# A change to a kernel

A Trainium2 kernel in Tile for eight cores. Each change is traced through the code before it is run; then its result is given, and at the end why.

## The inputs

From the reference program:

~~~python
kernel_name = 'mk_early_fusion_d1_tok_img2048_r4_8fb439'
~~~

The reference program's inputs, by name, type and shape, before any split over the cores:

~~~text
x: bfloat16 [8, 256, 64, 2]
txt: bfloat16 [8, 77, 512]
L0_tok_log_dt: bfloat16 [256]
L0_tok_B_ri: bfloat16 [256, 64, 2]
L0_tok_inv_A_real: bfloat16 [256, 64]
L0_tok_A_imag: bfloat16 [256, 64]
L0_attn_w_qkv: bfloat16 [512, 1536]
L0_attn_w_out: bfloat16 [512, 512]
L0_attn_decay_param: bfloat16 [16]
L0_ffn_w1: bfloat16 [2048, 512]
L0_ffn_b1: bfloat16 [2048]
L0_ffn_gamma: bfloat16 [2048]
L0_ffn_beta: bfloat16 [2048]
L0_ffn_w2: bfloat16 [512, 2048]
L0_ffn_b2: bfloat16 [512]
~~~

## The kernel

This version passes the check below.

~~~python
from concourse import mybir
from concourse.masks import make_identity
ALL = ("core_a", "core_b", "hbm")
F32 = mybir.dt.float32
BF = mybir.dt.bfloat16
H16 = mybir.dt.float16
ACT = mybir.ActivationFunctionType
OP = mybir.AluOpType
AX = mybir.AxisListType
ENG = mybir.EngineType
GROUPS = [list(range(8))]
LN2 = 0.6931471805599453
TILES = ((0, 128), (128, 128), (256, 77))
def input_shard_spec():
    return {
        "x": (None, ALL, None, None),
        "txt": (ALL, None, None),
        "L0_tok_log_dt": (ALL,),
        "L0_tok_B_ri": (ALL, None, None),
        "L0_tok_inv_A_real": (ALL, None),
        "L0_tok_A_imag": (ALL, None),
        "L0_ffn_w1": (ALL, None),
        "L0_ffn_w2": (None, ALL),
    }
def bc(ap, axis, n):
    v = ap.unsqueeze(axis)
    shape = list(v.shape)
    shape[axis] = n
    return v.broadcast_to(shape)
def kernel(tc, ins, outs):
    nc = tc.nc
    with tc.manual_schedule(engines={ENG.PE, ENG.Activation, ENG.DVE, ENG.SP}):
        body(tc, nc, ins, outs[0])
def body(tc, nc, ins, out):
    V, S, P, T = nc.vector, nc.scalar, nc.gpsimd, nc.tensor
    sb_cm = tc.sbuf_pool(name="sb", bufs=1)
    sb = sb_cm.__enter__()
    ps_cm = tc.psum_pool(name="ps", bufs=2)
    ps = ps_cm.__enter__()
    def bank(tag, shape, dt=F32, name="b"):
        return ps.tile(shape, dt, name=name, tag=tag, bufs=1 if tag in "oj" else 2)
    fp_cm = tc.sbuf_pool(name="fp", bufs=1)
    fp = fp_cm.__enter__()
    s1_cm = tc.sbuf_pool(name="s1", bufs=1)
    s1 = s1_cm.__enter__()
    pA = s1.tile([16, 2, 64], BF, name="pA")
    pL = s1.tile([16, 2], BF, name="pL")
    pI = s1.tile([16, 2, 64], BF, name="pI")
    pB = s1.tile([16, 2, 64, 2], BF, name="pB")
    xin = s1.tile([128, 2, 64, 2], BF, name="xin")
    S.dma_start(out=pL[:], in_=ins["L0_tok_log_dt"].rearrange("(h g) -> h g", g=2))
    nc.sync.dma_start(out=pA[:], in_=ins["L0_tok_inv_A_real"].rearrange("(h g) n -> h g n", g=2))
    S.dma_start(out=pI[:], in_=ins["L0_tok_A_imag"].rearrange("(h g) n -> h g n", g=2))
    nc.sync.dma_start(out=pB[:], in_=ins["L0_tok_B_ri"].rearrange("(h g) n r -> h g n r", g=2))
    nc.sync.dma_start(out=xin[:], in_=ins["x"].rearrange("c (h g) n r -> (c h) g n r", g=2))
    w1n = s1.tile([128, 2, 512], BF, name="w1n")
    w2n = s1.tile([128, 4, 256], BF, name="w2n")
    nc.sync.dma_start(out=w1n[:], in_=ins["L0_ffn_w1"].rearrange("(a p) d -> p a d", p=128))
    nc.sync.dma_start(out=w2n[:], in_=ins["L0_ffn_w2"].rearrange("(a p) f -> p a f", p=128))
    txn = s1.tile([77, 512], BF, name="txn")
    nc.sync.dma_start(out=txn[:], in_=ins["txt"].rearrange("b t d -> (b t) d"))
    decr = s1.tile([1, 16], BF, name="decr")
    nc.sync.dma_start(out=decr[:], in_=ins["L0_attn_decay_param"][:].unsqueeze(0))
    wq = sb.tile([128, 4, 1536], BF, name="wq")
    def load_wq(i):
        return nc.sync.dma_start(out=wq[:, i, :], in_=ins["L0_attn_w_qkv"][128 * i:128 * (i + 1), :])
    load_wq(0)
    load_wq(1)
    b1r = sb.tile([128, 2048], BF, name="b1r")
    b2b = sb.tile([128, 512], BF, name="b2b")
    gam = sb.tile([128, 2048], BF, name="gam")
    bet = sb.tile([128, 2048], BF, name="bet")
    wo = sb.tile([128, 4, 512], BF, name="wo")
    S.preload_act_table_set("natural_log_exp_and_others")
    idb = sb.tile([128, 128], BF, name="idb")
    make_identity(nc, idb[:])
    nln2 = s1.tile([128, 1], F32, name="nln2")
    P.memset(nln2[:], -LN2)
    Z = s1.tile([128, 2, 8, 2, 16], F32, name="Z")
    P.memset(Z[:, 0, 0], 1.0)
    P.memset(Z[:, 1, 0], 0.0)
    onesF = s1.tile([128, 128], F32, name="onesF")
    P.memset(onesF[:], 1.0)
    epst = sb.tile([128, 1], F32, name="epst")
    P.memset(epst[:], 1e-5)
    r1536 = sb.tile([128, 1], F32, name="r1536")
    P.memset(r1536[:], 1536.0)
    m1536 = sb.tile([128, 1], F32, name="m1536")
    P.memset(m1536[:], -1536.0)
    mhalf = sb.tile([128, 1], F32, name="mhalf")
    P.memset(mhalf[:], -0.5)
    idh = sb.tile([128, 128], H16, name="idh")
    P.tensor_copy(idh[:], idb[:])
    ndel = s1.tile([128, 130], F32, name="ndel")
    P.iota(ndel[:], pattern=[[-1, 130]], base=0, channel_multiplier=1, allow_small_or_imprecise_dtypes=True)
    P.tensor_scalar(ndel[:], ndel[:], 0.0, 1.0, op0=OP.min, op1=OP.mult)
    shm = sb.tile([128, 128], BF, name="shm")
    P.memset(shm[:], 0.0)
    P.memset(shm[0:1, 127:128], 1.0)
    onesD = sb.tile([128, 128], BF, name="onesD")
    P.memset(onesD[:], 1.0 / 512.0)
    ones1 = sb.tile([1, 128], BF, name="ones1")
    P.memset(ones1[:], 1.0)
    V.memset(b1r[:], 0.0)
    W = s1.tile([128, 2, 2, 8, 8, 16], BF, name="W")
    V.memset(W[0:64, :, 1].rearrange("p r c i h -> p r (c i h)"), 0.0)
    V.memset(W[64:128, :, 0].rearrange("p r c i h -> p r (c i h)"), 0.0)
    def warm(k):
        jb = bank("j", [128, 512], name="jb")
        for _ in range(k):
            T.matmul(jb[:], idb[:], wq[:, 0, 0:512], start=True, stop=True)
    pLb = s1.tile([16, 2, 64], BF, name="pLb")
    V.tensor_copy(pLb[:], bc(pL[:], 2, 64))
    fA, fL, fI = (t_[:].rearrange("h g n -> h (g n)") for t_ in (pA, pLb, pI))
    fB = pB[:].rearrange("h g n r -> h (g n) r")
    i16 = idb[0:16, 0:16]
    pp1 = bank("a", [128, 2, 16], name="pp1")
    T.matmul(pp1[:, 0], fL, i16, start=True, stop=True)
    T.matmul(pp1[:, 1], fA, i16, start=True, stop=False)
    T.matmul(pp1[:, 1], fL, i16, start=False, stop=True)
    ed = s1.tile([128, 2, 16], F32, name="ed")
    S.activation(ed[:, 1], pp1[:, 1], ACT.Exp, bias=nln2[:])
    S.activation(ed[:, 0], pp1[:, 0], ACT.Exp)
    pp2 = bank("t", [128, 3, 16], BF, name="pp2")
    T.transpose(pp2[:, 0], fI, i16)
    T.transpose(pp2[:, 1], fB[:, :, 0], i16)
    T.transpose(pp2[:, 2], fB[:, :, 1], i16)
    xp = bank("a", [128, 2, 128], BF, name="xp")
    xv = xin[:].rearrange("p g n r -> p (g n) r")
    for r in range(2):
        T.transpose(xp[:, r, :], xv[:, :, r], idb[:])
    ab = s1.tile([128, 2, 16], F32, name="ab")
    S.copy(ab[:], pp2[:, 1:3])
    C = s1.tile([128, 2, 8, 16], F32, name="C")
    S.copy(C[:].rearrange("p r c h -> p (r c h)"), xp[:].rearrange("p r f -> p (r f)"))
    dt = ed[:, 0]
    uz = s1.tile([128, 2, 16], F32, name="uz")
    V.tensor_scalar(uz[:, 0], ed[:, 1], 1.0, None, op0=OP.add, op1=OP.bypass)
    V.scalar_tensor_tensor(uz[:, 1], pp2[:, 0], 0.5, dt, op0=OP.mult, op1=OP.mult)
    sq = s1.tile([128, 2, 16], F32, name="sq")
    V.tensor_tensor(sq[:], uz[:], uz[:], op=OP.mult)
    den = s1.tile([128, 16], F32, name="den")
    V.tensor_tensor(den[:], sq[:, 0], sq[:, 1], op=OP.add)
    V.reciprocal(den[:], den[:])
    t2 = s1.tile([128, 2, 16], F32, name="t2")
    V.scalar_tensor_tensor(t2[:], uz[:], 2.0, bc(den[:], 1, 2), op0=OP.mult, op1=OP.mult)
    V.tensor_scalar(Z[:, 0, 1, 0], t2[:, 0], -1.0, None, op0=OP.add, op1=OP.bypass)
    V.tensor_scalar(Z[:, 1, 1, 0], t2[:, 1], -1.0, None, op0=OP.mult, op1=OP.bypass)
    nsq = [0]
    def csq(o, a):
        nsq[0] += 1
        p0 = s1.tile([128, 2, 16], F32, name=f"sq{nsq[0]}")
        V.tensor_tensor(p0[:], a, a, op=OP.mult)
        V.scalar_tensor_tensor(o[:, 1], a[:, 0], 2.0, a[:, 1], op0=OP.mult, op1=OP.mult)
        V.tensor_tensor(o[:, 0], p0[:, 0], p0[:, 1], op=OP.subtract)
    def cmul(eng, o, a, b, n, m, tag, cj=False):
        p0 = s1.tile([128, 2, n, m], F32, name=f"p0{tag}")
        p1 = s1.tile([128, 2, n, m], F32, name=f"p1{tag}")
        eng.tensor_tensor(p0[:], a, bc(bc(b[:, 0], 1, n), 1, 2), op=OP.mult)
        eng.tensor_tensor(p1[:], a, bc(bc(b[:, 1], 1, n), 1, 2), op=OP.mult)
        o0, o1 = (OP.add, OP.subtract) if cj else (OP.subtract, OP.add)
        eng.tensor_tensor(o[:, 0], p0[:, 0], p1[:, 1], op=o0)
        return eng.tensor_tensor(o[:, 1], p0[:, 1], p1[:, 0], op=o1)
    td = s1.tile([128, 2, 16], F32, name="td")
    P.tensor_tensor(td[:], t2[:], bc(dt, 1, 2), op=OP.mult)
    G = s1.tile([128, 2, 1, 16], F32, name="G")
    cmul(P, G[:], td[:].unsqueeze(2), ab[:], 1, 16, "g")
    Cp = s1.tile([128, 2, 8, 16], BF, name="Cp")
    cp_i = cmul(P, Cp[:], C[:], G[:, :, 0, :], 8, 16, "c")
    asum = s1.tile([128, 2], F32, name="asum")
    junk = s1.tile([128, 1024], BF, name="junk")
    S.activation(junk[:], w1n[:].rearrange("p a d -> p (a d)"), ACT.Abs, accum_out=asum[:, 0:1])
    S.activation(junk[:], w2n[:].rearrange("p a d -> p (a d)"), ACT.Abs, accum_out=asum[:, 1:2])
    psum2 = bank("t", [128, 2], name="psum2")
    T.matmul(psum2[:], onesF[:], asum[:], start=True, stop=True)
    csum = s1.tile([128, 2], F32, name="csum")
    csum_i = S.copy(csum[:], psum2[:])
    tT = sb.tile([128, 4, 77], BF, name="tT")
    ptx = bank("t", [128, 4, 78], BF, name="ptx")
    for i in range(4):
        T.transpose(ptx[:, i, 0:77], txn[:, 128 * i:128 * i + 128], idb[0:77, 0:77])
    S.copy(tT[:], ptx[:, :, 0:77])
    sqt2 = fp.tile([128, 4, 77], BF, name="sqt2")
    S.activation(sqt2[:], tT[:], ACT.Square)
    pdec = bank("t", [128, 16], name="pdec")
    T.matmul(pdec[:], ones1[:], decr[:], start=True, stop=True)
    lnd = sb.tile([128, 16], F32, name="lnd")
    S.activation(lnd[:], pdec[:], ACT.Exp, scale=-1.0)
    call = s1.tile([128, 8, 2], F32, name="call")
    with tc.issue_after(cp_i.ins):
        with tc.collective(replica_groups=GROUPS, shared_outs=[call[:]], sems=1, stream="s") as cc:
            (recv,) = cc.sems
            inc = cc.remote_dma_broadcast_einops(call[:], csum[:], remote_sem=recv, repeat="R p f -> S p R f")
            cc.wait_inc(recv, inc, acquire=[call[:]])
            call_send = cc.last_trigger
    for k in (1, 2):
        csq(Z[:, :, 2 * k, 0], Z[:, :, k, 0])
    csq(Z[:, :, 1, 1], Z[:, :, 4, 0])
    for k in (1, 2):
        csq(Z[:, :, 2 * k, 1], Z[:, :, k, 1])
    PP = s1.tile([128, 2, 8, 16], F32, name="PP")
    csq(PP[:, :, 1], Z[:, :, 4, 1])
    Zm = Z[:].rearrange("p r b c h -> p r b (c h)")
    cmul(V, Zm[:, :, 3:4], Zm[:, :, 2:3], Zm[:, :, 1], 1, 32, "z3")
    V.tensor_scalar(lnd[:], lnd[:], 1e30, 1.0, op0=OP.min, op1=OP.add)
    Z16 = s1.tile([128, 2, 8, 2, 16], H16, name="Z16")
    Z16m = Z16[:].rearrange("p r b c h -> p r b (c h)")
    S.copy(Z16[:, :, 0:5].rearrange("p r b c h -> p r (b c h)"), Z[:, :, 0:5].rearrange("p r b c h -> p r (b c h)"))
    cmul(V, Z16m[:, :, 5:8], Zm[:, :, 1:4], Zm[:, :, 4], 3, 32, "z5")
    P16 = s1.tile([128, 2, 8, 16], H16, name="P16")
    with tc.issue_after(call_send.ins):
        pa_i = cmul(P, PP[:, :, 2:3], PP[:, :, 1:2], PP[:, :, 1], 1, 16, "pa")
    ld = load_wq(2)
    tc.add_manual_dep(ld.ins, pa_i.ins.name,
                      mybir.DependencyInfo(mybir.DependencyClass.Sync, mybir.DependencyReason.DATA),
                      reason="the small gather goes first")
    load_wq(3)
    nc.sync.dma_start(out=wo[:], in_=ins["L0_attn_w_out"].rearrange("(a p) d -> p a d", p=128))
    nc.sync.dma_start(out=b1r[0:2, :], in_=ins["L0_ffn_b1"][:].unsqueeze(0).broadcast_to([2, 2048]))
    nc.sync.dma_start(out=b2b[:], in_=ins["L0_ffn_b2"][:].unsqueeze(0).broadcast_to([128, 512]))
    nc.sync.dma_start(out=gam[:], in_=ins["L0_ffn_gamma"][:].unsqueeze(0).broadcast_to([128, 2048]))
    nc.sync.dma_start(out=bet[:], in_=ins["L0_ffn_beta"][:].unsqueeze(0).broadcast_to([128, 2048]))
    cmul(P, PP[:, :, 3:5], PP[:, :, 1:3], PP[:, :, 2], 2, 16, "pb")
    cmul(P, P16[:, :, 5:8], PP[:, :, 1:4], PP[:, :, 4], 3, 16, "pc")
    for g in range(2):
        gs = slice(64 * g, 64 * g + 64)
        for r in range(2):
            S.copy(W[gs, r, g, :, 0, :], Cp[gs, r])
    S.activation(lnd[:], lnd[:], ACT.Ln)
    MM = sb.tile([128, 16, 130], BF, name="MM")
    EE = sb.tile([128, 16, 128], BF, name="EE")
    def mexp(h0, h1):
        for h in range(h0, h1):
            S.activation(MM[:, h, :], ndel[:], ACT.Exp, scale=lnd[:, h:h + 1])
    def esh(i):
        pe_ = bank("o", [128, 4, 128], name="pe_")
        T.matmul(pe_[:], shm[:], MM[:, 4 * i:4 * i + 4, 1:129], start=True, stop=True)
        return pe_
    mexp(0, 2)
    S.copy(P16[:, :, 1:5, :], PP[:, :, 1:5, :])
    mraw = s1.tile([128, 2], F32, name="mraw")
    for j in range(2):
        S.activation(junk[:, 0:8], call[:, :, j], ACT.Identity, scale=1.0 / (2048 * 512), accum_out=mraw[:, j:j + 1])
    mexp(2, 9)
    V16 = s1.tile([128, 2, 2, 64, 16], H16, name="V16")
    vp = s1.tile([128, 4, 8, 8, 16], H16, name="vp")
    for j, (ra, rb) in enumerate(((0, 0), (1, 1), (0, 1), (1, 0))):
        V.tensor_tensor(vp[:, j], bc(Z16[:, ra, :, 1], 2, 8), bc(Z16[:, rb, :, 0], 1, 8), op=OP.mult)
    fl = "p a b h -> p (a b h)"
    for r, o_ in ((0, OP.subtract), (1, OP.add)):
        V.tensor_tensor(V16[:, r, 0].rearrange("p j h -> p (j h)"), vp[:, 2 * r].rearrange(fl),
                        vp[:, 2 * r + 1].rearrange(fl), op=o_)
        S.copy(V16[:, r, 1].rearrange("p j h -> p (j h)"), V16[:, r, 0].rearrange("p j h -> p (j h)"))
    thr = sb.tile([128, 2, 2], F32, name="thr")
    V.tensor_scalar(thr[:, 0], mraw[:], 1e-5, 0.5, op0=OP.max, op1=OP.mult)
    V.tensor_scalar(thr[:, 1], mraw[:], 1e-5, -0.5, op0=OP.max, op1=OP.mult)
    mw = sb.tile([128, 2], F32, name="mw")
    Vw = V16[:].rearrange("p r d j h -> p r (d j) h")
    asrc = s1.tile([128, 8, 4, 16, 2], BF, name="asrc")
    def wgroup(eng, h0, h1):
        hs, nh = slice(h0, h1), h1 - h0
        pr = s1.tile([128, 4, 8, 7, nh], BF, name=f"pr{h0}")
        for j, (ra, rb) in enumerate(((0, 0), (1, 1), (1, 0), (0, 1))):
            eng.tensor_tensor(pr[:, j], bc(Cp[:, ra, :, hs], 2, 7), bc(P16[:, rb, 1:8, hs], 1, 8), op=OP.mult)
        for g in range(2):
            gs = slice(64 * g, 64 * g + 64)
            eng.tensor_tensor(W[gs, 0, g, :, 1:8, hs], pr[gs, 0], pr[gs, 1], op=OP.add)
            eng.tensor_tensor(W[gs, 1, g, :, 1:8, hs], pr[gs, 2], pr[gs, 3], op=OP.subtract)
    kp = [bank("ffot"[b], [128, 4, 2, 8, 8], name=f"kp{b}") for b in range(4)]
    def wmm(b):
        for h in range(4):
            for r in range(2):
                T.matmul(kp[b][:, h].rearrange("p g c i -> p (g c i)"), Vw[:, r, :, 4 * b + h],
                         W[:, r, :, :, :, 4 * b + h].rearrange("p g c i -> p (g c i)"),
                         start=(r == 0), stop=(r == 1))
    def evac(b, par):
        gs = slice(64 * par, 64 * par + 64)
        src = kp[b][gs, :, :, :, par::2].rearrange("p h g c i -> p (h g) c i")
        return asrc[gs, :, :, 4 * b:4 * b + 4, :].rearrange("p c i h g -> p (h g) c i"), src
    wgroup(P, 12, 16)
    wgroup(V, 0, 8)
    wgroup(V, 8, 12)
    st2 = bank("a", [128, 2, 128], name="st2")
    for i in range(4):
        T.matmul(st2[:, 0, 0:77], onesD[:], tT[:, i, :], start=(i == 0), stop=(i == 3))
    for i in range(4):
        T.matmul(st2[:, 1, 0:77], onesD[:], sqt2[:, i, :], start=(i == 0), stop=(i == 3))
    sgs = [[sb.tile([128, 1024], BF, name=f"sg{j}{u}") for u in range(2)] for j in range(2)]
    wts = [sb.tile([128, 2, 512], BF, name=f"wt{j}") for j in range(2)]
    def sign(j):
        wn = (w1n, w2n)[j][:].rearrange("p a d -> p (a d)")
        V.tensor_scalar(sgs[j][0][:], wn, thr[:, 0, j:j + 1], None, op0=OP.is_gt, op1=OP.bypass)
        V.tensor_scalar(sgs[j][1][:], wn, thr[:, 1, j:j + 1], -1.0, op0=OP.is_lt, op1=OP.mult)
    def wtrans(j, hb_):
        wp = bank("f" if hb_ else "o", [128, 512], name="wp")
        for c_ in range(4):
            if j == 0:
                kd, a = 2 * hb_ + c_ // 2, c_ % 2
                off = 512 * a + 128 * kd
            else:
                off = 256 * c_ + 128 * hb_
            for u in range(2):
                T.matmul(wp[:, 128 * c_:128 * c_ + 128], sgs[j][u][:, off:off + 128], idb[:],
                         start=(u == 0), stop=(u == 1))
        return wp
    lnst = {}
    def stats_act(t, st):
        n = TILES[t][1]
        mb = fp.tile([128, n], BF, name="mb", tag="mb", bufs=2)
        S.copy(mb[:], st[:, 0, 0:n])
        ms = fp.tile([128, n], F32, name="ms", tag="ms", bufs=2)
        S.activation(ms[:], st[:, 0, 0:n], ACT.Square)
        lnst[t] = (mb, ms, st)
    def hview(t):
        return tT[:] if t == 2 else kTv[:, :, 4 * t:4 * t + 4, :]
    def like(t, ap):
        return ap if t == 2 else ap.rearrange("p i (r h) -> p i r h", r=4)
    def ln_xm(t):
        n = TILES[t][1]
        mb = lnst[t][0]
        xm = fp.tile([128, 4, n], BF, name="xm", tag="xm", bufs=2)
        mv = mb[:] if t == 2 else mb[:].rearrange("p (r h) -> p r h", r=4)
        V.tensor_tensor(like(t, xm[:]), hview(t), bc(mv, 1, 4), op=OP.subtract)
        return xm
    def ln_var(t):
        n = TILES[t][1]
        _, ms, st = lnst[t]
        va = fp.tile([128, n], F32, name="va", tag="va", bufs=2)
        V.tensor_tensor(va[:], st[:, 1, 0:n], ms[:], op=OP.subtract)
        V.tensor_scalar(va[:], va[:], 0.0, None, op0=OP.max, op1=OP.bypass)
        S.activation(va[:], va[:], ACT.Ln, bias=epst[:])
        rs = fp.tile([128, n], BF, name="rs", tag="rs", bufs=2)
        S.activation(rs[:], va[:], ACT.Exp, scale=-0.5)
        return rs
    def ln_xn(t, xm, rs):
        n = TILES[t][1]
        xn = fp.tile([128, 4, n], BF, name="xn", tag="xn", bufs=3)
        V.tensor_tensor(xn[:], xm[:], bc(rs[:], 1, 4), op=OP.mult)
        return xn
    stats_act(2, st2)
    mexp(9, 16)
    P.affine_select(out=MM[:], in_=MM[:], compare_op=OP.is_ge, fill=0.0, base=0, pattern=[[0, 16], [1, 130]],
                    channel_multiplier=-1)
    warm(28)
    wmm(0)
    wmm(1)
    wmm(3)
    wmm(2)
    for b in range(2):
        for par in range(2):
            S.copy(*evac(b, par))
    xm2 = ln_xm(2)
    rs2_ = ln_var(2)
    V.tensor_copy(*evac(3, 0))
    S.copy(*evac(3, 1))
    V.tensor_copy(*evac(2, 0))
    S.copy(*evac(2, 1))
    xn2 = ln_xn(2, xm2, rs2_)
    warm(3)
    kT = sb.tile([128, 8, 128], BF, name="kT")
    with tc.collective(replica_groups=GROUPS, shared_outs=[kT[:]], sems=1, stream="k") as cc:
        (recv,) = cc.sems
        inc = cc.remote_dma_broadcast_einops(kT[:], asrc[:].rearrange("p c i h g -> p c (i h g)"),
                                             remote_sem=recv, rearrange="R P S F -> S P R F")
        cc.wait_inc(recv, inc, acquire=[kT[:]])
        kT_send = cc.last_trigger
    kTv = kT[:].rearrange("p r (i h) -> p i r h", i=4)
    wall = []
    def wsend(j):
        al = sb.tile([128, 8, 1024], BF, name=f"wall{j}")
        with tc.issue_after(kT_send.ins):
            with tc.collective(replica_groups=GROUPS, shared_outs=[al[:]], sems=1, stream=f"w{j}") as cc:
                (recv,) = cc.sems
                inc = cc.remote_dma_broadcast_einops(al[:], wts[j][:].rearrange("p a b -> p (a b)"), remote_sem=recv,
                                                     repeat="R p f -> S p R f")
                cc.wait_inc(recv, inc, acquire=[al[:]])
        wall.append(al)
    class St:
        pass
    A, B, X = St(), St(), St()
    tl = [A, B, X]
    for t, s in enumerate(tl):
        s.t, (s.t0, s.n) = t, TILES[t]
        s.sm = {}
    X.xn = xn2
    hd = "p (h d) -> p h d"
    hK = sb.tile([128, 4, 8, 32], BF, name="hK")
    hls = []
    for n in (128, 128, 77):
        h_ = fp.tile([n, 128], BF, name=f"hl{len(hls)}")
        P.memset(h_[:], 0.0)
        hls.append(h_)
    def small(s, nm, w=1, dt_=F32):
        s.sm[nm] = fp.tile([s.n, w], dt_, name=f"{nm}{s.t}")
        return s.sm[nm][:]
    def get(s, nm):
        return s.sm[nm][:]
    def tile_(pool, s, nm, shape, bufs, dt_=BF):
        v = pool.tile(shape, dt_, name=nm, tag=nm, bufs=bufs)
        setattr(s, nm, v)
        return v
    def sqt(s):
        tile_(fp, s, "sqt", [128, 4, s.n], 2)
        V.tensor_tensor(like(s.t, s.sqt[:]), hview(s.t), hview(s.t), op=OP.mult)
    def st(s):
        s.st = bank("t", [128, 2, 128], name="st")
        hv = hview(s.t)
        for i in range(4):
            T.matmul(s.st[:, 0, 0:s.n], onesD[:], hv[:, i], start=(i == 0), stop=(i == 3))
        for i in range(4):
            T.matmul(s.st[:, 1, 0:s.n], onesD[:], s.sqt[:, i, :], start=(i == 0), stop=(i == 3))
    def mb(s):
        stats_act(s.t, s.st)
    def xm(s):
        s.xm = ln_xm(s.t)
    def va(s):
        _, ms, st_ = lnst[s.t]
        tile_(fp, s, "va_", [128, s.n], 2, F32)
        V.tensor_tensor(s.va_[:], st_[:, 1, 0:s.n], ms[:], op=OP.subtract)
        V.tensor_scalar(s.va_[:], s.va_[:], 0.0, None, op0=OP.max, op1=OP.bypass)
    def lnv(s):
        S.activation(s.va_[:], s.va_[:], ACT.Ln, bias=epst[:])
        tile_(fp, s, "rs_", [128, s.n], 2)
        S.activation(s.rs_[:], s.va_[:], ACT.Exp, scale=-0.5)
    def xn(s):
        s.xn = ln_xn(s.t, s.xm, s.rs_)
    def proj(s, j, nm, tag):
        b_ = bank(tag, [s.n, 512], name=nm)
        for i in range(4):
            T.matmul(b_[:], s.xn[:, i, :], wq[:, i, 512 * j:512 * j + 512], start=(i == 0), stop=(i == 3))
        return b_
    def kp(s):
        s.kps = proj(s, 1, "kps", "a")
    def vp(s):
        s.vps = proj(s, 2, "vps", "a")
    def qp(s):
        s.qps = proj(s, 0, "qps", "f")
    def rk(s):
        S.activation(tile_(fp, s, "rk", [s.n, 512], 2)[:], s.kps[:], ACT.Relu)
    def ek(s):
        S.activation(tile_(fp, s, "ek", [s.n, 512], 2)[:], s.kps[:], ACT.Exp)
    def rq(s):
        S.activation(tile_(fp, s, "rq", [s.n, 512], 2)[:], s.qps[:], ACT.Relu)
    def eq(s):
        S.activation(tile_(fp, s, "eq", [s.n, 512], 2)[:], s.qps[:], ACT.Exp)
    def qm(s, eng):
        if eng == "V":
            V.tensor_scalar(s.eq[:], s.eq[:], 1.0, None, op0=OP.min, op1=OP.bypass)
        else:
            P.tensor_scalar(s.eq[:], s.eq[:], 1.0, 0.0, op0=OP.min, op1=OP.max)
    def qx(s):
        tile_(fp, s, "qx", [s.n, 16, 32], 3)
        P.tensor_tensor(s.qx[:].rearrange("p h d -> p (h d)"), s.eq[:], s.rq[:], op=OP.add)
    def kk(s):
        tile_(fp, s, "kk", [s.n, 16, 2, 32], 3)
        V.scalar_tensor_tensor(s.kk[:, :, 0, :], s.ek[:].rearrange(hd, h=16), 1.0, s.rk[:].rearrange(hd, h=16),
                               op0=OP.min, op1=OP.add)
    def kv(s):
        V.tensor_tensor(s.kk[:, :, 1, :], s.kk[:, :, 0, :], s.vps[:].rearrange(hd, h=16), op=OP.mult)
    def Sm(s, hf):
        n = s.n
        if hf == 0:
            s.S = [bank("t", [n, 8, 64], name=f"S{u}") for u in range(2)]
        for h in range(8):
            T.matmul(s.S[hf][:, h, :], MM[0:n, 8 * hf + h, 0:n], s.kk[:, 8 * hf + h].rearrange("p s d -> p (s d)"),
                     start=(h == 0), stop=(s.t == 0), skip_group_check=True)
    def Em(s, hf):
        n, pv = s.n, tl[s.t - 1]
        for h in range(8):
            T.matmul(s.S[hf][:, h, :], EE[:, 8 * hf + h, 0:n], pv.S16[:, 8 * hf + h].rearrange("p s d -> p (s d)"),
                     start=False, stop=True, skip_group_check=True)
    def Sev(s, hf):
        if hf == 0:
            tile_(fp, s, "S16", [s.n, 16, 2, 32], 2)
        S.copy(s.S16[:, 8 * hf:8 * hf + 8].rearrange("p h s d -> p h (s d)"), s.S[hf][:])
    def num(s):
        P.tensor_tensor(tile_(fp, s, "num", [s.n, 16, 32], 2)[:], s.qx[:], s.S16[:, :, 1, :], op=OP.mult)
    def t1(s):
        V.tensor_tensor(tile_(fp, s, "t1", [s.n, 16, 32], 2)[:], s.qx[:], s.S16[:, :, 0, :], op=OP.mult)
    def den(s):
        dn = small(s, "dn", 16)
        V.tensor_reduce(dn, s.t1[:], axis=AX.X, op=OP.add)
        V.tensor_scalar(dn, dn, 1e-6, None, op0=OP.max, op1=OP.bypass)
        with nc.allow_low_precision(reason="a factor of bf16 products"):
            V.reciprocal(small(s, "rden", 16, BF), dn)
    def at(s):
        V.tensor_tensor(tile_(fp, s, "at", [s.n, 16, 32], 2)[:], s.num[:], bc(get(s, "rden"), 2, 32), op=OP.mult)
    def pat(s):
        n = s.n
        s.pat = bank("o", [128, 4, 128], BF, name="pat")
        atf = s.at[:].rearrange("p h d -> p (h d)")
        for m in range(4):
            T.transpose(s.pat[:, m, 0:n], atf[:, 128 * m:128 * m + 128], idb[0:n, 0:n])
    def copy(eng, o, i):
        if eng == "A":
            S.copy(o, i)
        else:
            (V if eng == "V" else P).tensor_copy(o, i)
    def atT(s, eng):
        copy(eng, tile_(fp, s, "atT", [128, 4, s.n], 2)[:], s.pat[:, :, 0:s.n])
    def hk(t_):
        P.tensor_copy(hK[:, :, 4 * t_:4 * t_ + 4, :], kTv[:, :, 4 * t_:4 * t_ + 4, :])
    def ph0(s):
        s.ph = bank("a", [s.n, 512], name="ph")
        for i in range(4):
            T.matmul(s.ph[:, 128 * i:128 * i + 128],
                     tT[:, i, :] if s.t == 2 else hK[:, i, 4 * s.t:4 * s.t + 4, :].rearrange("p r h -> p (r h)"),
                     idb[:], start=(i == 0), stop=False, skip_group_check=True)
    def ph(s):
        for m in range(4):
            T.matmul(s.ph[:], s.atT[:, m, :], wo[:, m, :], start=False, stop=(m == 3), skip_group_check=True)
    def bn(s):
        V.bn_stats(small(s, "bst", 6), s.ph[:])
        V.bn_aggr(small(s, "mv", 2), get(s, "bst"))
    def nm(s):
        V.tensor_scalar(small(s, "nm"), get(s, "mv")[:, 0:1], -1.0, None, op0=OP.mult, op1=OP.bypass)
    def rsl(s):
        r = small(s, "rsl")
        P.tensor_scalar(r, get(s, "mv")[:, 1:2], 1e-5, 1.0, op0=OP.add, op1=OP.mult)
        P.tensor_tensor(r, r, mhalf[0:s.n, :], op=OP.pow)
    def cn(s):
        S.activation(tile_(f2, s, "cn", [s.n, 512], 2, F32)[:], s.ph[:], ACT.Identity, bias=get(s, "nm"))
    def hb(s):
        tile_(f2, s, "hb", [s.n, 512], 3, F32)
        P.tensor_scalar(s.hb[:], s.cn[:], get(s, "mv")[:, 0:1], 1.0, op0=OP.add, op1=OP.mult)
        P.tensor_tensor(s.hb[:], s.hb[:], b2b[0:s.n, :], op=OP.add)
    def am(s):
        V.tensor_reduce(small(s, "am"), s.cn[:], axis=AX.X, op=OP.max, apply_absolute_value=True)
    def qs(s):
        V.tensor_scalar(small(s, "m2"), get(s, "am"), get(s, "rsl"), 1e-5, op0=OP.mult, op1=OP.max)
        V.reciprocal(small(s, "rc"), get(s, "m2"))
        V.tensor_scalar(small(s, "qs"), get(s, "rc"), get(s, "rsl"), 127.0, op0=OP.mult, op1=OP.mult)
    def q1(s):
        S.activation(tile_(f2, s, "q1", [s.n, 512], 2, H16)[:], s.cn[:], ACT.Identity, bias=r1536[0:s.n, :],
                     scale=get(s, "qs"))
    def hl(s):
        n = s.n
        s.hl = hls[s.t]
        V.tensor_scalar(small(s, "iv"), get(s, "rc"), imw[0:n, 0:1], 127.0, op0=OP.mult, op1=OP.mult)
        V.tensor_scalar(small(s, "dq1"), get(s, "m2"), mw[0:n, 0:1], 1.0 / 127.0, op0=OP.mult, op1=OP.mult)
        V.tensor_copy(s.hl[:, 0:1], get(s, "iv"))
        V.tensor_tensor(s.hl[:, 1:2], get(s, "iv"), s.hl[:, 0:1], op=OP.subtract)
    def pt(s):
        n = s.n
        s.pt = bank("t", [128, 4, 128], H16, name="pt")
        for i in range(4):
            T.transpose(s.pt[:, i, 0:n], s.q1[:, 128 * i:128 * i + 128], idh[0:n, 0:n])
    def pb(s):
        s.pb = bank("o", [128, 128], BF, name="pb")
        T.transpose(s.pb[:, 0:s.n], s.hl[:], idb[0:s.n, 0:s.n])
    def xq(s):
        V.tensor_scalar(tile_(f2, s, "xq", [128, 4, s.n], 2)[:], s.pt[:, :, 0:s.n], -1536.0, None,
                        op0=OP.add, op1=OP.bypass)
    def hlT(s):
        V.tensor_copy(tile_(f2, s, "hlT", [128, s.n], 2)[:], s.pb[:, 0:s.n])
        tile_(f2, s, "g", [s.n, 2048], 2, H16)
        small(s, "sa", 4)
        small(s, "s2", 4)
    def f1(s, f):
        s.pf = getattr(s, "pf", {})
        pf = s.pf[f] = bank("f", [s.n, 512], name="pf")
        for i in range(4):
            T.matmul(pf[:].rearrange("p (r f) -> p r f", r=2), s.xq[:, i, :],
                     wall[0][:].rearrange("p r (k f) -> p r k f", k=4)[:, 2 * f:2 * f + 2, i, :],
                     start=(i == 0), stop=False)
        T.matmul(pf[:], s.hlT[:], b1r[:, 512 * f:512 * f + 512], start=False, stop=True)
    def gl(s, f):
        S.activation(s.g[:, 512 * f:512 * f + 512], s.pf[f][:], ACT.Gelu, scale=get(s, "dq1"),
                     accum_out=get(s, "sa")[:, f:f + 1])
    SQ = "AAA"
    def sq(s, f):
        gf = s.g[:, 512 * f:512 * f + 512]
        if SQ[s.t] == "A":
            jk = f2.tile([s.n, 512], H16, name="jk", tag="jk", bufs=1)
            S.activation(jk[:], gf, ACT.Square, accum_out=get(s, "s2")[:, f:f + 1])
        else:
            if not hasattr(s, "b2"):
                s.b2 = fp.tile([s.n, 4, 6], F32, name=f"b2{s.t}")
            V.bn_stats(s.b2[:, f], gf)
    def ms(s):
        if SQ[s.t] == "A":
            mu, mm, vr, s4 = (small(s, k) for k in ("mu", "mm", "vr", "s4"))
            V.tensor_reduce(mu, get(s, "sa"), axis=AX.X, op=OP.add)
            V.tensor_reduce(s4, get(s, "s2"), axis=AX.X, op=OP.add)
            V.tensor_scalar(mu, mu, 1.0 / 2048.0, None, op0=OP.mult, op1=OP.bypass)
            V.tensor_tensor(mm, mu, mu, op=OP.mult)
            V.scalar_tensor_tensor(vr, s4, 1.0 / 2048.0, mm, op0=OP.mult, op1=OP.subtract)
            s.mu_, s.vr_ = mu, vr
        else:
            mv2 = small(s, "mv2", 2)
            V.bn_aggr(mv2, s.b2[:])
            s.mu_, s.vr_ = mv2[:, 0:1], mv2[:, 1:2]
    def rs2(s):
        r = small(s, "rs2")
        P.tensor_scalar(r, s.vr_, 0.0, 1e-5, op0=OP.max, op1=OP.add)
        P.tensor_tensor(r, r, mhalf[0:s.n, :], op=OP.pow)
    PC = (1152, 1408, 1280)
    def yh(s):
        pc = PC[s.t]
        tile_(f2, s, "y", [s.n, 2048], 2, H16)
        V.tensor_scalar(s.y[:, pc:], s.g[:, pc:], s.mu_, get(s, "rs2"), op0=OP.subtract, op1=OP.mult)
    def yp(s):
        n, pc = s.n, PC[s.t]
        P.tensor_tensor(s.y[:, pc:], s.y[:, pc:], gam[0:n, pc:], op=OP.mult)
        P.tensor_tensor(s.y[:, pc:], s.y[:, pc:], bet[0:n, pc:], op=OP.add)
    def yl(s):
        n, pc = s.n, PC[s.t]
        V.tensor_scalar(s.y[:, 0:pc], s.g[:, 0:pc], s.mu_, get(s, "rs2"), op0=OP.subtract, op1=OP.mult)
        V.tensor_tensor(s.y[:, 0:pc], s.y[:, 0:pc], gam[0:n, 0:pc], op=OP.mult)
        V.tensor_tensor(s.y[:, 0:pc], s.y[:, 0:pc], bet[0:n, 0:pc], op=OP.add)
    def am2(s, u):
        pc = PC[s.t]
        if u == 0:
            small(s, "am2", 2)
        V.tensor_reduce(get(s, "am2")[:, u:u + 1], s.y[:, 0:pc] if u == 0 else s.y[:, pc:], axis=AX.X, op=OP.max,
                        apply_absolute_value=True)
    def qs2(s):
        n = s.n
        m2, rc = small(s, "m2b"), small(s, "rcb")
        V.tensor_scalar(m2, get(s, "am2")[:, 0:1], get(s, "am2")[:, 1:2], 1e-5, op0=OP.max, op1=OP.max)
        V.reciprocal(rc, m2)
        V.tensor_scalar(small(s, "qs2"), rc, 127.0, None, op0=OP.mult, op1=OP.bypass)
        V.tensor_scalar(small(s, "dq2"), m2, mw[0:n, 1:2], 1.0 / 127.0, op0=OP.mult, op1=OP.mult)
        tile_(f2, s, "q2", [n, 2048], 1, H16)
        tile_(f2, s, "gq", [128, 16, n], 2)
    def q2(s, q, eng):
        c = slice(512 * q, 512 * q + 512)
        if eng in "VG":
            (V if eng == "V" else P).tensor_scalar(s.q2[:, c], s.y[:, c], get(s, "qs2"),
                                                   1536.0 if eng == "V" else r1536[0:s.n, :],
                                                   op0=OP.mult, op1=OP.add)
        else:
            S.activation(s.q2[:, c], s.y[:, c], ACT.Identity, bias=r1536[0:s.n, :], scale=get(s, "qs2"))
    def pg(s, hf):
        n = s.n
        s.pg = getattr(s, "pg", {})
        s.pg[hf] = bank("t", [128, 8, 128], H16, name="pg")
        for i in range(8):
            c0 = 128 * (8 * hf + i)
            T.transpose(s.pg[hf][:, i, 0:n], s.q2[:, c0:c0 + 128], idh[0:n, 0:n])
    def gq(s, hf, eng):
        o_, i_ = s.gq[:, 8 * hf:8 * hf + 8, :], s.pg[hf][:, :, 0:s.n]
        if eng == "V":
            V.tensor_scalar(o_, i_, -1536.0, None, op0=OP.add, op1=OP.bypass)
        else:
            S.activation(o_, i_, ACT.Identity, bias=m1536[:])
    def po(s, hf):
        if hf == 0:
            s.po = bank("o", [s.n, 512], name="po")
        for i in range(8 * hf, 8 * hf + 8):
            T.matmul(s.po[:], s.gq[:, i, :],
                     wall[1][:].rearrange("p r (b d) -> p (r b) d", b=2)[:, i, :], start=(i == 0), stop=(i == 15))
    def ot(s):
        V.scalar_tensor_tensor(tile_(f2, s, "ot", [s.n, 512], 2)[:], s.po[:], get(s, "dq2"), s.hb[:],
                               op0=OP.mult, op1=OP.add)
    def og(s):
        t, t0, n = s.t, s.t0, s.n
        o_ = f2.tile([n, 8, 512], BF, name="og", tag="og", bufs=2)
        with tc.collective(replica_groups=GROUPS, shared_outs=[o_[:]], sems=1, stream=f"o{t}") as cc:
            (recv,) = cc.sems
            inc = cc.remote_dma_broadcast_einops(o_[:], s.ot[:], remote_sem=recv, repeat="R p f -> S p R f")
            cc.wait_inc(recv, inc, acquire=[o_[:]])
        nc.sync.dma_start(out=out[:, t0:t0 + n, :].rearrange("b p d -> p b d"), in_=o_[:])
    wps, pes = {}, {}
    def wtr(j, h_):
        wps[j, h_] = wtrans(j, h_)
    def wcopy(j, h_, eng):
        copy(eng, wts[j][:, h_], wps[j, h_][:])
    def es(i):
        pes[i] = esh(i)
    def ec(i, eng):
        copy(eng, EE[:, 4 * i:4 * i + 4, :], pes[i][:])
    imw = sb.tile([128, 2], F32, name="imw")
    V.tensor_scalar(mw[:], mraw[:], 1e-5, None, op0=OP.max, op1=OP.bypass)
    V.reciprocal(imw[:], mw[:])
    def gtab():
        dummy = fp.tile([1, 1], F32, name="dummy")
        S.activation(dummy[:], epst[0:1, :], ACT.Gelu)
    sign(0)
    sign(1)
    s1_cm.__exit__(None, None, None)
    f2_cm = tc.sbuf_pool(name="f2", bufs=1, reuse_waits="tile")
    f2 = f2_cm.__enter__()
    ph0(X)
    es(1)
    qp(X)
    ec(1, "A")
    es(0)
    eq(X)
    hk(1)
    sqt(B)
    wtr(1, 1)
    ec(0, "V")
    rq(X)
    st(B)
    hk(0)
    wcopy(1, 1, "A")
    qm(X, "V")
    es(3)
    sqt(A)
    qx(X)
    wtr(0, 1)
    mb(B)
    ec(3, "V")
    st(A)
    wcopy(0, 1, "A")
    va(B)
    kp(X)
    mb(A)
    xm(B)
    lnv(B)
    va(A)
    es(2)
    ek(X)
    xn(B)
    lnv(A)
    ec(2, "V")
    warm(1)
    kp(B)
    rk(X)
    xm(A)
    xn(A)
    qp(B)
    ek(B)
    kk(X)
    rk(B)
    kp(A)
    rq(B)
    kk(B)
    eq(B)
    qp(A)
    ek(A)
    qm(B, "G")
    rk(A)
    vp(A)
    qx(B)
    eq(A)
    kk(A)
    gtab()
    wtr(1, 0)
    kv(A)
    qm(A, "G")
    wcopy(1, 0, "V")
    warm(1)
    Sm(A, 0)
    rq(A)
    vp(B)
    Sev(A, 0)
    qx(A)
    Sm(A, 1)
    kv(B)
    wtr(0, 0)
    Sev(A, 1)
    wcopy(0, 0, "A")
    Sm(B, 0)
    num(A)
    t1(A)
    Em(B, 0)
    vp(X)
    den(A)
    Sev(B, 0)
    wsend(0)
    Sm(B, 1)
    Em(B, 1)
    kv(X)
    Sev(B, 1)
    at(A)
    warm(1)
    Sm(X, 0)
    pat(A)
    num(B)
    t1(B)
    Em(X, 0)
    den(B)
    atT(A, "A")
    Sm(X, 1)
    Em(X, 1)
    Sev(X, 0)
    ph0(A)
    ph(A)
    Sev(X, 1)
    at(B)
    num(X)
    t1(X)
    pat(B)
    bn(A)
    atT(B, "A")
    nm(A)
    rsl(A)
    den(X)
    cn(A)
    warm(7)
    ph0(B)
    hb(A)
    ph(B)
    am(A)
    qs(A)
    bn(B)
    q1(A)
    wsend(1)
    hl(A)
    rsl(B)
    warm(6)
    pt(A)
    nm(B)
    pb(A)
    xq(A)
    cn(B)
    hlT(A)
    at(X)
    warm(1)
    f1(A, 0)
    hb(B)
    am(B)
    qs(B)
    f1(A, 1)
    gl(A, 0)
    hl(B)
    sq(A, 0)
    pat(X)
    f1(A, 2)
    gl(A, 1)
    atT(X, "V")
    sq(A, 1)
    ph(X)
    q1(B)
    pb(B)
    gl(A, 2)
    bn(X)
    pt(B)
    f1(A, 3)
    sq(A, 2)
    hlT(B)
    nm(X)
    rsl(X)
    xq(B)
    cn(X)
    f1(B, 0)
    gl(A, 3)
    am(X)
    hb(X)
    sq(A, 3)
    qs(X)
    f1(B, 1)
    gl(B, 0)
    ms(A)
    q1(X)
    f1(B, 2)
    hl(X)
    sq(B, 0)
    rs2(A)
    gl(B, 1)
    pb(X)
    pt(X)
    hlT(X)
    yh(A)
    xq(X)
    sq(B, 1)
    warm(1)
    f1(B, 3)
    yp(A)
    yl(A)
    gl(B, 2)
    sq(B, 2)
    f1(X, 0)
    gl(B, 3)
    am2(A, 0)
    sq(B, 3)
    f1(X, 1)
    gl(X, 0)
    ms(B)
    f1(X, 2)
    gl(X, 1)
    am2(A, 1)
    rs2(B)
    sq(X, 0)
    f1(X, 3)
    gl(X, 2)
    qs2(A)
    sq(X, 2)
    q2(A, 2, "V")
    q2(A, 0, "G")
    yh(B)
    yl(B)
    gl(X, 3)
    q2(A, 1, "G")
    sq(X, 3)
    q2(A, 3, "G")
    warm(5)
    pg(A, 0)
    sq(X, 1)
    yp(B)
    pg(A, 1)
    gq(A, 0, "A")
    am2(B, 0)
    gq(A, 1, "A")
    warm(1)
    po(A, 0)
    ms(X)
    am2(B, 1)
    rs2(X)
    po(A, 1)
    qs2(B)
    yh(X)
    q2(B, 2, "A")
    q2(B, 0, "G")
    q2(B, 1, "V")
    yl(X)
    q2(B, 3, "A")
    yp(X)
    warm(1)
    pg(B, 0)
    pg(B, 1)
    gq(B, 0, "A")
    ot(A)
    gq(B, 1, "A")
    am2(X, 0)
    warm(3)
    po(B, 0)
    og(A)
    am2(X, 1)
    po(B, 1)
    qs2(X)
    q2(X, 0, "V")
    q2(X, 3, "A")
    q2(X, 1, "V")
    q2(X, 2, "V")
    pg(X, 0)
    ot(B)
    pg(X, 1)
    gq(X, 0, "V")
    og(B)
    gq(X, 1, "A")
    po(X, 0)
    po(X, 1)
    ot(X)
    og(X)
    f2_cm.__exit__(None, None, None)
    fp_cm.__exit__(None, None, None)
    ps_cm.__exit__(None, None, None)
    sb_cm.__exit__(None, None, None)
~~~

## The check

Each version is built for the chip and then run in the instruction-level simulator with its race detector on. The run must end, and the outputs must be finite and agree with the reference within bounds. A version can fail by a data race, a semaphore race, a deadlock, NaN or inf, wrong values, a read of memory that it has not written, or a refusal by the build. The simulator fills memory that was never written with NaN and refuses most reads of bytes that still belong to an earlier tile. Tile gives a tile its slot at its first write; tiles of one tag take their slots in the order in which the code first writes them, while other ready work may be reordered; a deadlock over slots is found when the kernel is built.

## Change 1, to the kernel above

~~~diff
--- before.py
+++ after.py
@@ -1,4 +1,5 @@
 from concourse import mybir
+from concourse.libnrt import PhysicalAddress, get_dma_mask_from_physical, logical_to_physical_core_id
 from concourse.masks import make_identity
 ALL = ("core_a", "core_b", "hbm")
 F32 = mybir.dt.float32
@@ -651,16 +652,28 @@
             T.matmul(s.po[:], s.gq[:, i, :],
                      wall[1][:].rearrange("p r (b d) -> p (r b) d", b=2)[:, i, :], start=(i == 0), stop=(i == 15))
     def ot(s):
-        V.scalar_tensor_tensor(tile_(f2, s, "ot", [s.n, 512], 2)[:], s.po[:], get(s, "dq2"), s.hb[:],
-                               op0=OP.mult, op1=OP.add)
-    def og(s):
-        t, t0, n = s.t, s.t0, s.n
-        o_ = f2.tile([n, 8, 512], BF, name="og", tag="og", bufs=2)
-        with tc.collective(replica_groups=GROUPS, shared_outs=[o_[:]], sems=1, stream=f"o{t}") as cc:
+        s.og = f2.tile([s.n, 8, 512], BF, name="og", tag="og", bufs=2)
+        V.scalar_tensor_tensor(s.og[:, 0, :], s.po[:], get(s, "dq2"), s.hb[:], op0=OP.mult, op1=OP.add)
+    def og(s, c0, w):
+        cols = slice(c0, c0 + w)
+        if c0 == 0:
+            s.recv = None
+        with tc.collective(replica_groups=GROUPS, shared_outs=[s.og[:, :, cols]], sems=1, stream=f"o{s.t}{c0}") as cc:
             (recv,) = cc.sems
-            inc = cc.remote_dma_broadcast_einops(o_[:], s.ot[:], remote_sem=recv, repeat="R p f -> S p R f")
-            cc.wait_inc(recv, inc, acquire=[o_[:]])
-        nc.sync.dma_start(out=out[:, t0:t0 + n, :].rearrange("b p d -> p b d"), in_=o_[:])
+            for arm in tc.SwitchCoreId([ENG.Pool], n=128):
+                rank, here = arm.logical % 8, arm.pa.phys
+                root = arm.logical - rank
+                if rank:
+                    there = logical_to_physical_core_id(root)
+                    pa = PhysicalAddress.from_phys(there)
+                    cc.remote_dma(s.og[:, rank, cols], s.og[:, 0, cols], remote_sem=recv, pid=pa.pnc,
+                                  routing_id=pa.rid, dma_engine_mask=get_dma_mask_from_physical(here, there))
+                else:
+                    cc.wait_entry_barrier(synchronizes=[s.og[:, 1:, cols]])
+                    n_ = sum(bin(get_dma_mask_from_physical(logical_to_physical_core_id(root + k), here)).count("1")
+                             for k in range(1, 8))
+                    cc.wait_inc(recv, n_, acquire=[s.og[:, 1:, cols]])
+        nc.sync.dma_start(out=out[:, s.t0:s.t0 + s.n, cols].rearrange("b p d -> p b d"), in_=s.og[:, :, cols])
     wps, pes = {}, {}
     def wtr(j, h_):
         wps[j, h_] = wtrans(j, h_)
@@ -917,7 +930,7 @@
     am2(X, 0)
     warm(3)
     po(B, 0)
-    og(A)
+    og(A, 0, 512)
     am2(X, 1)
     po(B, 1)
     qs2(X)
@@ -929,12 +942,12 @@
     ot(B)
     pg(X, 1)
     gq(X, 0, "V")
-    og(B)
+    og(B, 0, 512)
     gq(X, 1, "A")
     po(X, 0)
     po(X, 1)
     ot(X)
-    og(X)
+    og(X, 0, 512)
     f2_cm.__exit__(None, None, None)
     fp_cm.__exit__(None, None, None)
     ps_cm.__exit__(None, None, None)
~~~

### Trace

1. The diff, hunk by hunk.
- Import hunk: `PhysicalAddress`, `get_dma_mask_from_physical` and `logical_to_physical_core_id` are added.
- `ot`: the tile "ot" ([n,512], bufs 2) goes away. `s.og` ([n,8,512] bf16, tag "og", bufs 2) is now made in `ot`, and the DVE result goes to `s.og[:, 0, :]`.
- `og`: takes `c0, w`. The broadcast becomes a core switch on Pool: ranks 1 to 7 send one block, and rank 0 waits. The output DMA reads `s.og[:, :, cols]`.
- Calls: `og(A, 0, 512)`, `og(B, 0, 512)` and `og(X, 0, 512)`, so `cols` is 0:512 every time.

2. Space. A partition of `og` holds 8*512*2 = 8192 bytes, two slots as before. The tag "ot", 2*1024 bytes, is gone, so f2 shrinks by 2 KiB. No space fault arises.

3. The new operand of `ot`. The DVE reads `s.po` (PSUM fp32), the scalar `dq2` and `s.hb` (SBUF fp32), and writes 512 adjacent bf16 elements of SBUF. Only one tensor input is in PSUM, which is the limit the Trainium skill gives for a VectorE instruction. All operands start at partition 0. The instruction is legal.

4. Slots. First writes come in the order `ot(A)`, `ot(B)`, `ot(X)`. A takes slot 0, B takes slot 1, and X needs slot 0 again. Can `ot(X)` wait on something behind it? It needs the end of A's accesses: A's send or wait on Pool, and A's output DMA on SP. `og(A, 0, 512)` stands before `po(B, 1)`, far ahead of `ot(X)`. That DMA depends on A's collective, which depends on `ot(A)`. None of these needs X, so there is no cycle on one core.

5. Waits across cores. Each non-root core sends after its own `ot`. Root waits for `n_`, the sum over k = 1 to 7 of the bits in the mask from core root+k to root. Each sender's mask is `get_dma_mask_from_physical(here, there)`, with `here` its own address and `there` root's. The arguments agree in order: for k = 1, 4 and 7 the sum takes the same source and destination as that sender. If a send raises `recv` once per engine in its mask, the total matches. How `remote_dma` counts is not in the printed lines, so this is left there.

6. Could a remote write reach root's slot 0 while root's SP still reads A's data from it? X's block lands in `s.og[:, rank]`, the bytes of A's block. Root's `ot(X)` takes the slot only after A's DMA, and the collective lists `s.og[:, :, cols]` in `shared_outs`. Root also calls `cc.wait_entry_barrier(synchronizes=[s.og[:, 1:, cols]])`, since it sends nothing itself. The destinations are 1 to 7, disjoint from root's local block 0, and different ranks write different blocks. Nothing printed shows two unordered writers on root.

7. Contents on root. Block 0 is root's own result and block r comes from rank r, whose source is its own `s.og[:, 0, cols]`. The old broadcast put rank R's tile at `o_[:, R, :]`. `out[:, t0:t0+n, cols]` rearranged to "p b d" then takes block b as batch b. With root = rank 0 the order agrees, so root's values are right.

8. Contents on a non-root core, for example rank 3 and tile A. The local writes to its `s.og` are traced: `V.scalar_tensor_tensor(s.og[:, 0, :], ...)` writes block 0. In the switch, the branch `if rank:` only reads block 0 and sends it to `pid=pa.pnc` of root. No other core targets rank 3, because every `there` is `logical_to_physical_core_id(root)`. Blocks 1 to 7 are therefore written by nobody on this core.

9. Who reads them? The line `nc.sync.dma_start(out=out[:, s.t0:s.t0 + s.n, cols].rearrange("b p d -> p b d"), in_=s.og[:, :, cols])` stands outside the `for arm` loop and has no condition on rank. The switch names only `ENG.Pool`, so SP runs this DMA on every core. Rank 3 reads 128*7*512 elements of A that it never wrote. The same holds for B, and for X with 77 partitions.

10. Does something else fill those bytes on rank 3? Before the change, `remote_dma_broadcast_einops` with "R p f -> S p R f" filled all eight blocks on every core. No memset of `s.og` exists. f2 is opened after `s1_cm.__exit__`, so its space may be s1's old bytes; either those bytes still belong to an earlier tile, or they are never-written NaN. For X, slot 0 last held A's tile, whose blocks 1 to 7 were not filled there either. Listing the bytes in `shared_outs`, or in `acquire` within root's arm, orders accesses but stores no data on rank 3.

11. Could that read be harmless? Rank 3's output would be wrong in batches 1 to 7, and its block 0 would hold rank 3's batch in place of batch 0. If only rank 0's output were compared, and reads on the other cores were not policed, the version would stand. The printed lines do not say which cores' outputs are compared. The check as stated refuses a read of unwritten memory whatever happens to the result afterwards.

12. Core range. `n=128` makes 128 arms with `rank = arm.logical % 8`, which divides the cores into eights like `GROUPS`. Pool is not among the manually scheduled engines. The signatures of the imported helpers are not printed and no verdict rests on them.

13. Weighing. Root's path closes in placement, slot reuse and, as far as printed, counting. The fault is on the seven other cores: their SP DMA reads blocks 1 to 7 of `s.og`, which nothing writes there. It is met first at `og(A, 0, 512)` on every schedule, ahead of any comparison of values. NaN in the output, or wrong values, would be its later form. The forecast is a read of unwritten or stale memory; the remaining doubt is whether non-root cores are held to that rule.

Verdict before the run: it reads memory that it has not written, or goes out of bounds (chance of passing: 35 in 100).

### Result

The version read memory that it had not written, or went out of bounds.

~~~text
concourse.bass_interp.WorkerFailure: Worker process crashed during simulation: 2 (exit code 1), 4 (exit code 1), 6 (exit code 1), 7 (exit code 1), 8 (exit code 1)
Worker 2 raised RuntimeError: Attempt to read data for sbuf tensor og_1315 (id: 259) accessed memory that's potentially conflicting with
- vp_333 (line 247, id: 80)
- asrc_346 (line 260, id: 83)
- pr12_351 (line 263, id: 84)
~~~

## Why change 1 failed

Another version passed the same check. Against the failing version:

~~~diff
--- before.py
+++ after.py
@@ -660,7 +660,7 @@
             s.recv = None
         with tc.collective(replica_groups=GROUPS, shared_outs=[s.og[:, :, cols]], sems=1, stream=f"o{s.t}{c0}") as cc:
             (recv,) = cc.sems
-            for arm in tc.SwitchCoreId([ENG.Pool], n=128):
+            for arm in tc.SwitchCoreId([ENG.Pool, ENG.SP], n=128):
                 rank, here = arm.logical % 8, arm.pa.phys
                 root = arm.logical - rank
                 if rank:
@@ -673,7 +673,8 @@
                     n_ = sum(bin(get_dma_mask_from_physical(logical_to_physical_core_id(root + k), here)).count("1")
                              for k in range(1, 8))
                     cc.wait_inc(recv, n_, acquire=[s.og[:, 1:, cols]])
-        nc.sync.dma_start(out=out[:, s.t0:s.t0 + s.n, cols].rearrange("b p d -> p b d"), in_=s.og[:, :, cols])
+                    nc.sync.dma_start(out=out[:, s.t0:s.t0 + s.n, cols].rearrange("b p d -> p b d"),
+                                      in_=s.og[:, :, cols])
     wps, pes = {}, {}
     def wtr(j, h_):
         wps[j, h_] = wtrans(j, h_)
~~~

In `og`, a core of rank 1 to 7 writes only `s.og[:, 0, cols]`, through `ot`, and sends that block to root. Every `cc.remote_dma` targets `root`, so blocks 1 to 7 on those cores receive nothing. Yet `nc.sync.dma_start(... in_=s.og[:, :, cols])` stood after the `for arm` loop, and the switch named only `[ENG.Pool]`, so SP ran it on every core. On the seven other cores it read seven unfilled blocks. Those bytes lie in space that f2 took after `s1_cm.__exit__`, and the simulator still counts them as `vp_333`, `asrc_346` and `pr12_351`, hence the refusal on `og_1315`. Five workers are listed as crashed. Which of the three `og` tiles it was is not printed; A's, read first in code order, is likely.

The repair adds `ENG.SP` to the switch and moves the DMA into the `else:` arm, so only root, whose blocks 1 to 7 arrive under `cc.wait_inc(recv, n_, acquire=[s.og[:, 1:, cols]])`, reads and stores all eight. That is a cure: the faulty read is gone.

The deciding rule, from the task's check, is that the simulator refuses most reads of bytes still belonging to an earlier tile, this DMA's among them. On a chip (not run) the seven cores would store stale SBUF bytes as batches 1 to 7; whether anyone uses their outputs is not printed.

The trace in hindsight. The forecast was right. Steps 8 and 9 decided it: nobody writes blocks 1 to 7 on a non-root core, and the DMA after the join reads them there. No step that carries the verdict is false. Step 4's "wait on Pool" is inexact for `cc.wait_inc`: by default it holds no engine, and root's later accesses of the acquired blocks wait for the count; the step's conclusion stands. The figure 128*7*512 in step 9 recounts correctly, as do 8192 bytes and 2 KiB in step 2. Step 10 left two forms open, an earlier tile's bytes or NaN; the message settles it for earlier tiles of s1. Step 11's doubt, whether non-root cores are held to the rule, is settled: they are. Step 5 rested on the unprinted count of `remote_dma`; the passing version keeps the same send and sum. Step 6 closed partly on "Nothing printed shows", an absence.

To carry over. When a broadcast becomes a gather to one core, check on each other core that every later read of the receive buffer, especially one after the rank switch, touches only blocks that core has filled.
